# Re-budgeting the on-chip rings of the DLRM tower kernel (activations, PSUM banks, products, z), with a new side-job schedule, paired quad sums and a pipelined last tower

A Trainium2 kernel in raw Bass, reviewed for correctness before it was run.

## The reference

~~~python
import numpy as np
import jax
import jax.numpy as jnp
def _softmax(x, axis=-1):
    return jax.nn.softmax(x, axis=axis)
def _gelu(x):
    return jax.nn.gelu(x, approximate=True)
def _silu(x):
    return jax.nn.silu(x)
def _sigmoid(x):
    return jax.nn.sigmoid(x)
def _layernorm(x, axis=-1, eps=1e-05):
    m = jnp.mean(x, axis=axis, keepdims=True)
    v = jnp.var(x, axis=axis, keepdims=True)
    return (x - m) / jnp.sqrt(v + eps)
def _scatter_add(tgt, idx, src, axis=0):
    return tgt.at[idx].add(src)
def _segment_sum(src, seg, n):
    return jax.ops.segment_sum(src, seg, n)
kernel_name = 'mk_dlrm_tower_d1_rec_r8_ef8a60'
def setup_inputs(seed: int=0):
    np.random.seed(seed)
    _w = jnp.asarray
    def _rec_inputs():
        import jax
        import jax.numpy as jnp
        _tk = jax.random.key(seed)
        dense_ctx = jax.random.normal(jax.random.fold_in(_tk, 190), (2048, 16), jnp.float32)
        ids = jnp.stack([jax.random.randint(jax.random.fold_in(_tk, 200 + f), (2048,), 0, v, jnp.int32) for f, v in enumerate([125000, 12500, 12500, 1250, 1250, 125000, 12500, 12500, 1000, 125000, 12500, 12500, 1000, 1000, 1250, 12500, 1000, 12500, 1250, 1000, 1000, 1250, 1000, 1250, 1000, 1250, 1000, 1000, 1000, 1250, 1250, 1000])], axis=1)
        tbl_0 = 0.05 * jax.random.normal(jax.random.fold_in(_tk, 500 + 0), (125000, 64), jnp.float32)
        tbl_1 = 0.05 * jax.random.normal(jax.random.fold_in(_tk, 500 + 1), (12500, 64), jnp.float32)
        tbl_2 = 0.05 * jax.random.normal(jax.random.fold_in(_tk, 500 + 2), (12500, 64), jnp.float32)
        tbl_3 = 0.05 * jax.random.normal(jax.random.fold_in(_tk, 500 + 3), (1250, 64), jnp.float32)
        tbl_4 = 0.05 * jax.random.normal(jax.random.fold_in(_tk, 500 + 4), (1250, 64), jnp.float32)
        tbl_5 = 0.05 * jax.random.normal(jax.random.fold_in(_tk, 500 + 5), (125000, 64), jnp.float32)
        tbl_6 = 0.05 * jax.random.normal(jax.random.fold_in(_tk, 500 + 6), (12500, 64), jnp.float32)
        tbl_7 = 0.05 * jax.random.normal(jax.random.fold_in(_tk, 500 + 7), (12500, 64), jnp.float32)
        tbl_8 = 0.05 * jax.random.normal(jax.random.fold_in(_tk, 500 + 8), (1000, 64), jnp.float32)
        tbl_9 = 0.05 * jax.random.normal(jax.random.fold_in(_tk, 500 + 9), (125000, 64), jnp.float32)
        tbl_10 = 0.05 * jax.random.normal(jax.random.fold_in(_tk, 500 + 10), (12500, 64), jnp.float32)
        tbl_11 = 0.05 * jax.random.normal(jax.random.fold_in(_tk, 500 + 11), (12500, 64), jnp.float32)
        tbl_12 = 0.05 * jax.random.normal(jax.random.fold_in(_tk, 500 + 12), (1000, 64), jnp.float32)
        tbl_13 = 0.05 * jax.random.normal(jax.random.fold_in(_tk, 500 + 13), (1000, 64), jnp.float32)
        tbl_14 = 0.05 * jax.random.normal(jax.random.fold_in(_tk, 500 + 14), (1250, 64), jnp.float32)
        tbl_15 = 0.05 * jax.random.normal(jax.random.fold_in(_tk, 500 + 15), (12500, 64), jnp.float32)
        tbl_16 = 0.05 * jax.random.normal(jax.random.fold_in(_tk, 500 + 16), (1000, 64), jnp.float32)
        tbl_17 = 0.05 * jax.random.normal(jax.random.fold_in(_tk, 500 + 17), (12500, 64), jnp.float32)
        tbl_18 = 0.05 * jax.random.normal(jax.random.fold_in(_tk, 500 + 18), (1250, 64), jnp.float32)
        tbl_19 = 0.05 * jax.random.normal(jax.random.fold_in(_tk, 500 + 19), (1000, 64), jnp.float32)
        tbl_20 = 0.05 * jax.random.normal(jax.random.fold_in(_tk, 500 + 20), (1000, 64), jnp.float32)
        tbl_21 = 0.05 * jax.random.normal(jax.random.fold_in(_tk, 500 + 21), (1250, 64), jnp.float32)
        tbl_22 = 0.05 * jax.random.normal(jax.random.fold_in(_tk, 500 + 22), (1000, 64), jnp.float32)
        tbl_23 = 0.05 * jax.random.normal(jax.random.fold_in(_tk, 500 + 23), (1250, 64), jnp.float32)
        tbl_24 = 0.05 * jax.random.normal(jax.random.fold_in(_tk, 500 + 24), (1000, 64), jnp.float32)
        tbl_25 = 0.05 * jax.random.normal(jax.random.fold_in(_tk, 500 + 25), (1250, 64), jnp.float32)
        tbl_26 = 0.05 * jax.random.normal(jax.random.fold_in(_tk, 500 + 26), (1000, 64), jnp.float32)
        tbl_27 = 0.05 * jax.random.normal(jax.random.fold_in(_tk, 500 + 27), (1000, 64), jnp.float32)
        tbl_28 = 0.05 * jax.random.normal(jax.random.fold_in(_tk, 500 + 28), (1000, 64), jnp.float32)
        tbl_29 = 0.05 * jax.random.normal(jax.random.fold_in(_tk, 500 + 29), (1250, 64), jnp.float32)
        tbl_30 = 0.05 * jax.random.normal(jax.random.fold_in(_tk, 500 + 30), (1250, 64), jnp.float32)
        tbl_31 = 0.05 * jax.random.normal(jax.random.fold_in(_tk, 500 + 31), (1000, 64), jnp.float32)
        _rk = jax.random.fold_in(_tk, 7)
        W_top1 = 0.0441942 * jax.random.normal(jax.random.fold_in(_tk, 801), (512, 512), jnp.float32)
        W_top2 = 0.0441942 * jax.random.normal(jax.random.fold_in(_tk, 802), (512, 256), jnp.float32)
        W_top3 = 0.0625 * jax.random.normal(jax.random.fold_in(_tk, 803), (256, 1), jnp.float32)
        b_top1 = jnp.zeros((512,), jnp.float32)
        b_top2 = jnp.zeros((256,), jnp.float32)
        return (dense_ctx, ids, tbl_0, tbl_1, tbl_2, tbl_3, tbl_4, tbl_5, tbl_6, tbl_7, tbl_8, tbl_9, tbl_10, tbl_11, tbl_12, tbl_13, tbl_14, tbl_15, tbl_16, tbl_17, tbl_18, tbl_19, tbl_20, tbl_21, tbl_22, tbl_23, tbl_24, tbl_25, tbl_26, tbl_27, tbl_28, tbl_29, tbl_30, tbl_31, W_top1, b_top1, W_top2, b_top2, W_top3)
    dense_ctx, ids, tbl_0, tbl_1, tbl_2, tbl_3, tbl_4, tbl_5, tbl_6, tbl_7, tbl_8, tbl_9, tbl_10, tbl_11, tbl_12, tbl_13, tbl_14, tbl_15, tbl_16, tbl_17, tbl_18, tbl_19, tbl_20, tbl_21, tbl_22, tbl_23, tbl_24, tbl_25, tbl_26, tbl_27, tbl_28, tbl_29, tbl_30, tbl_31, W_top1, b_top1, W_top2, b_top2, W_top3 = _rec_inputs()
    def _L0_rec_setup():
        import jax, jax.numpy as jnp
        import numpy as np
        B, F, E = (512, 32, 64)
        P = F * (F - 1) // 2
        key = jax.random.key(seed)
        k1, k2 = jax.random.split(key)
        x = jax.random.normal(k1, (B, F, E), dtype=jnp.float32)
        kernel = jax.random.normal(k2, (E, P, E), dtype=jnp.float32) * 0.05
        return {'x': x, 'kernel': kernel}
    _L0_rec_all = _L0_rec_setup()
    _L0_rec_in = {k: v for k, v in _L0_rec_all.items() if k in ('kernel',)}
    del _L0_rec_all
    return {'dense_ctx': dense_ctx, 'ids': ids, 'tbl_0': tbl_0, 'tbl_1': tbl_1, 'tbl_2': tbl_2, 'tbl_3': tbl_3, 'tbl_4': tbl_4, 'tbl_5': tbl_5, 'tbl_6': tbl_6, 'tbl_7': tbl_7, 'tbl_8': tbl_8, 'tbl_9': tbl_9, 'tbl_10': tbl_10, 'tbl_11': tbl_11, 'tbl_12': tbl_12, 'tbl_13': tbl_13, 'tbl_14': tbl_14, 'tbl_15': tbl_15, 'tbl_16': tbl_16, 'tbl_17': tbl_17, 'tbl_18': tbl_18, 'tbl_19': tbl_19, 'tbl_20': tbl_20, 'tbl_21': tbl_21, 'tbl_22': tbl_22, 'tbl_23': tbl_23, 'tbl_24': tbl_24, 'tbl_25': tbl_25, 'tbl_26': tbl_26, 'tbl_27': tbl_27, 'tbl_28': tbl_28, 'tbl_29': tbl_29, 'tbl_30': tbl_30, 'tbl_31': tbl_31, 'W_top1': W_top1, 'b_top1': b_top1, 'W_top2': W_top2, 'b_top2': b_top2, 'W_top3': W_top3, 'L0_rec_kernel': _L0_rec_in['kernel']}
def reference(dense_ctx, ids, tbl_0, tbl_1, tbl_2, tbl_3, tbl_4, tbl_5, tbl_6, tbl_7, tbl_8, tbl_9, tbl_10, tbl_11, tbl_12, tbl_13, tbl_14, tbl_15, tbl_16, tbl_17, tbl_18, tbl_19, tbl_20, tbl_21, tbl_22, tbl_23, tbl_24, tbl_25, tbl_26, tbl_27, tbl_28, tbl_29, tbl_30, tbl_31, W_top1, b_top1, W_top2, b_top2, W_top3, L0_rec_kernel):
    import jax
    import jax.numpy as jnp
    def _L0_rec_ref(x, kernel):
        import jax, jax.numpy as jnp
        import numpy as np
        B, F, E = (512, 32, 64)
        P = F * (F - 1) // 2
        nf = x.shape[1]
        row_idx, col_idx = np.triu_indices(nf, k=1)
        p = x[:, row_idx, :]
        q = x[:, col_idx, :]
        kp = jnp.einsum('bpe,fpe,bpf->bp', p, kernel, q)
        return kp
    e = jnp.stack([tbl_0[ids[:, 0]], tbl_1[ids[:, 1]], tbl_2[ids[:, 2]], tbl_3[ids[:, 3]], tbl_4[ids[:, 4]], tbl_5[ids[:, 5]], tbl_6[ids[:, 6]], tbl_7[ids[:, 7]], tbl_8[ids[:, 8]], tbl_9[ids[:, 9]], tbl_10[ids[:, 10]], tbl_11[ids[:, 11]], tbl_12[ids[:, 12]], tbl_13[ids[:, 13]], tbl_14[ids[:, 14]], tbl_15[ids[:, 15]], tbl_16[ids[:, 16]], tbl_17[ids[:, 17]], tbl_18[ids[:, 18]], tbl_19[ids[:, 19]], tbl_20[ids[:, 20]], tbl_21[ids[:, 21]], tbl_22[ids[:, 22]], tbl_23[ids[:, 23]], tbl_24[ids[:, 24]], tbl_25[ids[:, 25]], tbl_26[ids[:, 26]], tbl_27[ids[:, 27]], tbl_28[ids[:, 28]], tbl_29[ids[:, 29]], tbl_30[ids[:, 30]], tbl_31[ids[:, 31]]], axis=1)
    z = _L0_rec_ref(e, L0_rec_kernel)
    z = z.reshape(z.shape[0], -1)
    h = jnp.concatenate([z, dense_ctx], axis=1)
    h = jnp.maximum(h @ W_top1 + b_top1, 0.0)
    h = jnp.maximum(h @ W_top2 + b_top2, 0.0)
    y = h @ W_top3
    return y
_drawn_inputs = setup_inputs
def setup_inputs(seed=0):
    import zlib
    import numpy as np
    out = dict(_drawn_inputs(seed))
    spreads = {'b_top1': (0.0, 0.1), 'b_top2': (0.0, 0.1)}
    factors = {'tbl_0': 6.413,
     'tbl_1': 5.931,
     'tbl_2': 5.79,
     'tbl_3': 5.841,
     'tbl_4': 4.74,
     'tbl_5': 6.029,
     'tbl_6': 5.631,
     'tbl_7': 5.011,
     'tbl_8': 5.646,
     'tbl_9': 5.807,
     'tbl_10': 5.564,
     'tbl_11': 5.427,
     'tbl_12': 5.258,
     'tbl_13': 5.173,
     'tbl_14': 5.735,
     'tbl_15': 5.652,
     'tbl_16': 5.334,
     'tbl_17': 5.952,
     'tbl_18': 5.013,
     'tbl_19': 5.405,
     'tbl_20': 5.226,
     'tbl_21': 5.622,
     'tbl_22': 5.976,
     'tbl_23': 5.897,
     'tbl_24': 5.938,
     'tbl_25': 5.478,
     'tbl_26': 5.614,
     'tbl_27': 5.534,
     'tbl_28': 5.855,
     'tbl_29': 5.589,
     'tbl_30': 5.66,
     'tbl_31': 6.04}
    for name, (base, spread) in spreads.items():
        noise = np.random.default_rng([zlib.crc32(name.encode()), seed]).standard_normal(out[name].shape)
        drawn = base * np.exp(spread * noise) if base else spread * noise
        out[name] = jnp.asarray(drawn.astype(out[name].dtype))
    for name, factor in factors.items():
        out[name] = (out[name] * factor).astype(out[name].dtype)
    return out
~~~

## The kernel before

This version passed the check below.

~~~python
from contextlib import ExitStack
import concourse.bass as bass
from concourse import mybir
F32 = mybir.dt.float32
I32 = mybir.dt.int32
ALU = mybir.AluOpType
ACT = mybir.ActivationFunctionType
B, F, E = 2048, 32, 64
DENSE, H1, H2 = 16, 512, 256
P = 128
N = 512
CHUNKS = B // N
TILES = N // P
PAIRS = F // 2
ROW_RING = 4
SPECIALS = PAIRS // 4
def duo_list():
    duos = []
    for q in range(1, PAIRS):
        own = [("block", s, q) for s in range(q)]
        if q % 4 == 3:
            at = len(own) if q < PAIRS - 1 else 8
            own.insert(at, ("special", q // 4, None))
        duos += own
    return duos
DUO = duo_list()
DUOS = len(DUO)
QUADS = DUOS // 2
FIRST_DUO = {q: DUO.index(("block", 0, q)) for q in range(1, PAIRS)}
SPECIAL_DUO = {u: DUO.index(("special", u, None)) for u in range(SPECIALS)}
Z_QUADS = P // 8
Z_BANKS = -(-QUADS // Z_QUADS)
SUM_ROWS = 2 * (QUADS - (Z_BANKS - 1) * Z_QUADS)
PIECES = [(0, 4)] + [(d, d + 8) for d in range(4, DUOS, 8)]
def field_pair(duo, bank, half):
    kind, s, q = duo
    if kind == "block":
        return 2 * q + bank, 2 * s + half
    a, b, c, d = range(4 * s, 4 * s + 4)
    if bank:
        return (2 * b + 1, 2 * b) if half else (2 * a + 1, 2 * a)
    return (2 * c, 2 * c + 1) if half else (2 * d, 2 * d + 1)
def z_rows():
    rows, dense = [], 0
    for kb in range(Z_BANKS):
        for r in range(P):
            column_tile, s, half = r // 32, r % 32 // 2, r % 2
            quad = kb * Z_QUADS + s
            if quad < QUADS:
                duo = DUO[2 * quad + column_tile // 2]
                rows.append(tuple(sorted(field_pair(duo, column_tile % 2, half))))
            else:
                rows.append(dense)
                dense += 1
    return rows
def side_schedule():
    before = {(c, d): [] for c in range(CHUNKS) for d in range(DUOS)}
    for c in range(CHUNKS):
        for q in range(PAIRS):
            if c == 0:
                at = 0 if q < 2 else max(0, min(FIRST_DUO[q] - 2, 30 + 6 * (q - 8) if q > 7 else DUOS))
                before[0, at - at % 2].append(("turn", 0, q))
            elif q < 8:
                d = 80 + 6 * q if c == 1 else 62 + 7 * q
                before[c - 1, d - d % 2].append(("turn", c, q))
            else:
                d = 4 + 7 * (q - 8)
                before[c, d - d % 2].append(("turn", c, q))
    for c in range(CHUNKS - 1):
        for n in range(4):
            before[c + 1, 6 + 6 * n].append(("layer1", c, n))
        for n in range(2):
            before[c + 1, 34 + 6 * n].append(("layer2", c, n))
        before[c + 1, 46].append(("layer3", c, 0))
    after = [("layer1", CHUNKS - 1, n) for n in range(4)] + [("layer2", CHUNKS - 1, n) for n in range(2)]
    after.append(("layer3", CHUNKS - 1, 0))
    return before, after
SIDE_BEFORE, SIDE_AFTER = side_schedule()
SIDE_ORDER = [job for c in range(CHUNKS) for d in range(DUOS) for job in SIDE_BEFORE[c, d]] + SIDE_AFTER
SIDE = {job: k for k, job in enumerate(SIDE_ORDER)}
def dlrm_tower(nc, ids, tables, pair_kernel, dense, w1, b1, w2, b2, w3, out):
    with ExitStack() as ctx:
        def psum(name, shape):
            return ctx.enter_context(nc.psum_tensor(name, shape, F32))
        def sem(name):
            return ctx.enter_context(nc.semaphore(name))
        def sb(name, shape, dt=F32):
            return ctx.enter_context(nc.sbuf_tensor(name, shape, dt))
        kernel_sb = sb("kernel_sb", [P, DUOS, 2 * E])
        xt = sb("xt", [P, 2, PAIRS, N])
        special = sb("special", [P, 2, 2, N])
        rows = sb("rows", [P, ROW_RING, TILES, 2, E])
        products = sb("products", [P, 4, 2, N])
        z_sb = sb("z_sb", [P, 2, Z_BANKS, N])
        w1_sb = sb("w1_sb", [P, 4, H1])
        w2_sb = sb("w2_sb", [P, 4, H2])
        w3_sb = sb("w3_sb", [P, 2, 32])
        b1_sb = sb("b1_sb", [P, 4])
        b2_sb = sb("b2_sb", [P, 2])
        h1_sb = sb("h1_sb", [P, 4, N])
        h2_sb = sb("h2_sb", [P, 2, N])
        y_sb = sb("y_sb", [P, N])
        idx = sb("idx", [P, CHUNKS, TILES, F], I32)
        identity = sb("identity", [P, P])
        selector = sb("selector", [P, 62])
        y_ps = [psum(f"y_ps{i}", [P, 2, N]) for i in range(2)]
        sum_ps = [psum(f"sum_ps{i}", [P, N]) for i in range(2)]
        side_ps = [psum(f"side_ps{i}", [P, N]) for i in range(2)]
        ids_landed = [sem(f"ids_landed{i}") for i in range(2)]
        rows_landed = [sem(f"rows_landed{i}") for i in range(ROW_RING)]
        identity_cleared = sem("identity_cleared")
        identity_made = sem("identity_made")
        selector_cleared = sem("selector_cleared")
        selector_made = sem("selector_made")
        kernel_landed = [sem(f"kernel_landed{i}") for i in range(len(PIECES))]
        weights_landed = sem("weights_landed")
        dense_landed = [sem(f"dense_landed{c}") for c in range(CHUNKS)]
        side_ready = sem("side_ready")
        side_kept = sem("side_kept")
        special_kept = sem("special_kept")
        duo_ready = sem("duo_ready")
        duo_multiplied = sem("duo_multiplied")
        quad_summed = sem("quad_summed")
        bank_kept = sem("bank_kept")
        out_written = sem("out_written")
        LAST_BANK = Z_BANKS - 1
        def banks_kept(c, kb):
            return c * (Z_BANKS + 3) + (kb + 1 if kb < LAST_BANK else Z_BANKS + 3)
        block = ctx.enter_context(nc.Block())
        @block.gpsimd
        def _(pool):
            nc.gpsimd.memset(identity[:], 0.0).then_inc(identity_cleared, 1)
            pool.wait_ge(identity_cleared, 1)
            nc.gpsimd.affine_select(out=identity[:], in_=identity[:], compare_op=ALU.not_equal, fill=1.0, base=0,
                                    pattern=[[-1, P]], channel_multiplier=1).then_inc(identity_made, 1)
            for c in range(CHUNKS):
                if c < 2:
                    pool.wait_ge(ids_landed[c], 16)
                for q in range(PAIRS):
                    slot = q % ROW_RING
                    if c or q >= ROW_RING:
                        before = c * PAIRS + q - ROW_RING
                        pool.wait_ge(side_ready, SIDE["turn", before // PAIRS, before % PAIRS] + 1)
                    for h in range(2):
                        j = 2 * q + h
                        for t in range(TILES):
                            pool.indirect_dma_start(rows[:, slot, t, h, :], None, tables[j],
                                                    bass.IndirectOffsetOnAxis(ap=idx[:, c, t, j:j + 1], axis=0)
                                                    ).then_inc(rows_landed[slot], 16)
        @block.sync
        def _(sp):
            sp.dma_start(idx[:, 0], ids[:, 0]).then_inc(ids_landed[0], 16)
            for p, (lo, hi) in enumerate(PIECES):
                sp.dma_start(kernel_sb[:, lo:hi, :], pair_kernel[:, lo:hi, :]).then_inc(kernel_landed[p], 16)
                if p == 3:
                    sp.dma_start(idx[:, 1:], ids[:, 1:]).then_inc(ids_landed[1], 16)
            for dst, src in ((w1_sb, w1), (w2_sb, w2), (w3_sb, w3), (b1_sb, b1), (b2_sb, b2)):
                sp.dma_start(dst[:], src).then_inc(weights_landed, 16)
            def place_dense(c):
                for g in range(4):
                    sp.dma_start(z_sb[32 * g + SUM_ROWS:32 * g + 32, c % 2, LAST_BANK, :],
                                 dense[4 * g:4 * g + 4, c * N:c * N + N]).then_inc(dense_landed[c], 16)
            place_dense(0)
            place_dense(1)
            for c in range(CHUNKS):
                if c + 2 < CHUNKS:
                    sp.wait_ge(side_ready, SIDE["layer1", c, 3] + 1)
                    place_dense(c + 2)
                sp.wait_ge(side_kept, SIDE["layer3", c, 0] + 1)
                sp.dma_start(out[:, c * N:c * N + N], y_sb[32 * c:32 * c + 1, :]).then_inc(out_written, 16)
            sp.wait_ge(out_written, CHUNKS * 16)
        @block.tensor
        def _(pe):
            def turn(c, q):
                k = SIDE["turn", c, q]
                pe.wait_ge(rows_landed[q % ROW_RING], (c * (PAIRS // ROW_RING) + q // ROW_RING + 1) * 2 * TILES * 16)
                if k >= 2:
                    pe.wait_ge(side_kept, k - 1)
                for t in range(TILES):
                    last = nc.tensor.transpose(side_ps[k % 2][:, t * P:(t + 1) * P],
                                               rows[:, q % ROW_RING, t].rearrange("p h e -> p (h e)"), identity[:])
                last.then_inc(side_ready, 1)
            def layer1(c, n):
                k = SIDE["layer1", c, n]
                if n == 0:
                    pe.wait_ge(bank_kept, banks_kept(c, LAST_BANK))
                    pe.wait_ge(dense_landed[c], 4 * 16)
                    if c == 0:
                        pe.wait_ge(weights_landed, 5 * 16)
                pe.wait_ge(side_kept, k - 1)
                for kb in range(4):
                    last = nc.tensor.matmul(side_ps[k % 2][:], w1_sb[:, kb, n * P:n * P + P], z_sb[:, c % 2, kb, :],
                                            start=(kb == 0), stop=(kb == 3))
                last.then_inc(side_ready, 1)
            def layer2(c, n):
                k = SIDE["layer2", c, n]
                pe.wait_ge(side_kept, max(k - 1, SIDE["layer1", c, 3] + 1))
                for kb in range(4):
                    last = nc.tensor.matmul(side_ps[k % 2][:], w2_sb[:, kb, n * P:n * P + P], h1_sb[:, kb, :],
                                            start=(kb == 0), stop=(kb == 3))
                last.then_inc(side_ready, 1)
            def layer3(c):
                k = SIDE["layer3", c, 0]
                pe.wait_ge(side_kept, max(k - 1, SIDE["layer2", c, 1] + 1))
                for kb in range(2):
                    last = nc.tensor.matmul(side_ps[k % 2][32 * c:32 * c + 32, :], w3_sb[:, kb, :], h2_sb[:, kb, :],
                                            start=(kb == 0), stop=(kb == 1))
                last.then_inc(side_ready, 1)
            def side(job):
                kind, c, n = job
                if kind == "turn":
                    turn(c, n)
                elif kind == "layer1":
                    layer1(c, n)
                elif kind == "layer2":
                    layer2(c, n)
                else:
                    layer3(c)
            def bilinear(c, d):
                g = c * DUOS + d
                if g >= 2:
                    pe.wait_ge(duo_multiplied, g - 1)
                kind, s, q = DUO[d]
                y, x = y_ps[g % 2], xt[:, c % 2]
                low, high = slice(0, E), slice(E, P)
                if kind == "block":
                    nc.tensor.matmul(y[:, 0, :], kernel_sb[low, d, :], x[low, q, :], start=True, stop=True)
                    last = nc.tensor.matmul(y[:, 1, :], kernel_sb[high, d, :], x[high, q, :], start=True, stop=True)
                else:
                    nc.tensor.matmul(y[low, 0, :], kernel_sb[low, d, low], x[low, 4 * s + 3, :], start=True, stop=True)
                    nc.tensor.matmul(y[low, 1, :], kernel_sb[high, d, low], x[high, 4 * s, :], start=True, stop=True)
                    nc.tensor.matmul(y[high, 0, :], kernel_sb[low, d, high], x[low, 4 * s + 2, :], start=True, stop=True)
                    last = nc.tensor.matmul(y[high, 1, :], kernel_sb[high, d, high], x[high, 4 * s + 1, :],
                                            start=True, stop=True)
                last.then_inc(duo_ready, 1)
            def add_up(c, quad):
                g = c * QUADS + quad
                pe.wait_ge(duo_multiplied, 2 * g + 2)
                kb, s = quad // Z_QUADS, quad % Z_QUADS
                if s == 0 and c * Z_BANKS + kb >= 2:
                    free = c * Z_BANKS + kb - 2
                    pe.wait_ge(bank_kept, banks_kept(free // Z_BANKS, free % Z_BANKS))
                for m in range(4):
                    last = nc.tensor.matmul(sum_ps[kb % 2][32 * m:32 * m + 32, :], selector[:, 30 - 2 * s:62 - 2 * s],
                                            products[:, (2 * g + m // 2) % 4, m % 2, :],
                                            start=(s == 0), stop=(s == Z_QUADS - 1 or quad == QUADS - 1))
                last.then_inc(quad_summed, 1)
            pe.wait_ge(identity_made, 1)
            pe.wait_ge(selector_made, 2)
            for c in range(CHUNKS):
                stored, pieces = 0, 0
                for d in range(DUOS):
                    for job in SIDE_BEFORE[c, d]:
                        side(job)
                    kind, s, q = DUO[d]
                    need = SIDE["turn", c, q if kind == "block" else 4 * s + 3] + 1
                    if need > stored:
                        stored = need
                        pe.wait_ge(side_kept, stored)
                    if c == 0 and pieces < len(PIECES) and PIECES[pieces][0] == d:
                        pe.wait_ge(kernel_landed[pieces], 16)
                        pieces += 1
                    bilinear(c, d)
                    if d % 2 and d > 2:
                        add_up(c, d // 2 - 1)
                    elif d == 1 and c:
                        add_up(c - 1, QUADS - 1)
            add_up(CHUNKS - 1, QUADS - 1)
            for job in SIDE_AFTER:
                side(job)
        @block.scalar
        def _(act):
            def copy(dst, src):
                return nc.scalar.activation(dst, src, ACT.Copy)
            def store(c, q):
                k = SIDE["turn", c, q]
                if c >= 2 and q == 0:
                    act.wait_ge(duo_multiplied, (c - 1) * DUOS)
                act.wait_ge(side_ready, k + 1)
                copy(xt[:, c % 2, q, :], side_ps[k % 2][:]).then_inc(side_kept, 1)
            def keep1(c, n):
                k = SIDE["layer1", c, n]
                if c == 0 and n == 0:
                    act.wait_ge(weights_landed, 5 * 16)
                act.wait_ge(side_ready, k + 1)
                nc.scalar.activation(h1_sb[:, n, :], side_ps[k % 2][:], ACT.Relu,
                                     bias=b1_sb[:, n:n + 1]).then_inc(side_kept, 1)
            def keep2(c, n):
                k = SIDE["layer2", c, n]
                act.wait_ge(side_ready, k + 1)
                nc.scalar.activation(h2_sb[:, n, :], side_ps[k % 2][:], ACT.Relu,
                                     bias=b2_sb[:, n:n + 1]).then_inc(side_kept, 1)
            def keep3(c):
                k = SIDE["layer3", c, 0]
                act.wait_ge(side_ready, k + 1)
                copy(y_sb[32 * c:32 * c + 32, :], side_ps[k % 2][32 * c:32 * c + 32, :]).then_inc(side_kept, 1)
            def keep(job):
                kind, c, n = job
                if kind == "turn":
                    store(c, n)
                elif kind == "layer1":
                    keep1(c, n)
                elif kind == "layer2":
                    keep2(c, n)
                else:
                    keep3(c)
            def special_slots(c, u):
                n = c * SPECIALS + u
                if n >= 2:
                    before = n - 2
                    act.wait_ge(duo_multiplied, before // SPECIALS * DUOS + SPECIAL_DUO[before % SPECIALS] + 1)
                act.wait_ge(side_kept, SIDE["turn", c, 4 * u + 3] + 1)
                low, high, x = slice(0, E), slice(E, P), xt[:, c % 2]
                copy(special[low, u % 2, 1, :], x[low, 4 * u, :]).then_inc(special_kept, 1)
                copy(special[high, u % 2, 1, :], x[low, 4 * u + 1, :]).then_inc(special_kept, 1)
                copy(special[high, u % 2, 0, :], x[high, 4 * u + 2, :]).then_inc(special_kept, 1)
                copy(special[low, u % 2, 0, :], x[high, 4 * u + 3, :]).then_inc(special_kept, 1)
            def copy_bank(c, kb):
                act.wait_ge(quad_summed, c * QUADS + min(Z_QUADS * (kb + 1), QUADS))
                if c >= 2 and kb == 0:
                    act.wait_ge(side_ready, SIDE["layer1", c - 2, 3] + 1)
                if kb < LAST_BANK:
                    copy(z_sb[:, c % 2, kb, :], sum_ps[kb % 2][:]).then_inc(bank_kept, 1)
                else:
                    for g in range(4):
                        part = slice(32 * g, 32 * g + SUM_ROWS)
                        copy(z_sb[part, c % 2, kb, :], sum_ps[kb % 2][part, :]).then_inc(bank_kept, 1)
            for c in range(CHUNKS):
                for d in range(DUOS):
                    for job in SIDE_BEFORE[c, d]:
                        keep(job)
                        if c == 0 and job[0] == "turn" and job[1] == 0 and job[2] % 4 == 3:
                            special_slots(0, job[2] // 4)
                    for u in range(SPECIALS):
                        if c and d == max(0, SPECIAL_DUO[u] - 14):
                            special_slots(c, u)
                    if d % 2 and d > 2 and (d // 2) % Z_QUADS == 0:
                        copy_bank(c, d // 2 // Z_QUADS - 1)
                    if d == 1 and c:
                        copy_bank(c - 1, LAST_BANK)
            copy_bank(CHUNKS - 1, LAST_BANK)
            for job in SIDE_AFTER:
                keep(job)
        @block.vector
        def _(dve):
            nc.vector.memset(selector[:], 0.0).then_inc(selector_cleared, 1)
            dve.wait_ge(selector_cleared, 1)
            nc.vector.memset(selector[0:E, 30:31], 1.0).then_inc(selector_made, 1)
            nc.vector.memset(selector[E:P, 31:32], 1.0).then_inc(selector_made, 1)
            for c in range(CHUNKS):
                for d in range(DUOS):
                    g = c * DUOS + d
                    if g >= 4:
                        dve.wait_ge(quad_summed, g // 2 - 1)
                    dve.wait_ge(duo_ready, g + 1)
                    kind, s, q = DUO[d]
                    if kind == "block":
                        by = xt[:, c % 2, s, :].unsqueeze(1).to_broadcast([P, 2, N])
                    else:
                        dve.wait_ge(special_kept, 4 * (c * SPECIALS + s + 1))
                        by = special[:, s % 2]
                    nc.vector.tensor_tensor(products[:, g % 4], y_ps[g % 2][:], by, ALU.mult).then_inc(duo_multiplied, 1)
def kernel(**inputs):
    import numpy as np
    import concourse.bacc as bacc
    from concourse.bass_utils import run_bass_kernel_spmd
    pair_number = {}
    for i in range(F):
        for j in range(i + 1, F):
            pair_number[i, j] = len(pair_number)
    ids = np.ascontiguousarray(np.asarray(inputs["ids"]).reshape(CHUNKS, TILES, P, F).transpose(2, 0, 1, 3))
    by_pair = np.asarray(inputs["L0_rec_kernel"]).transpose(1, 0, 2)
    pair_kernel = np.empty((2, E, DUOS, 2, E), np.float32)
    for d, duo in enumerate(DUO):
        for bank in range(2):
            for half in range(2):
                moving, by = field_pair(duo, bank, half)
                own = by_pair[pair_number[by, moving]] if by < moving else by_pair[pair_number[moving, by]].T
                pair_kernel[bank, :, d, half, :] = own
    pair_kernel = pair_kernel.reshape(P, DUOS, 2 * E)
    pairs = len(pair_number)
    w1_rows = [pair_number[r] if isinstance(r, tuple) else pairs + r for r in z_rows()]
    w1 = np.ascontiguousarray(np.asarray(inputs["W_top1"])[w1_rows].reshape(4, P, H1).transpose(1, 0, 2))
    w2 = np.ascontiguousarray(np.asarray(inputs["W_top2"]).reshape(4, P, H2).transpose(1, 0, 2))
    w3 = np.ascontiguousarray(np.broadcast_to(np.asarray(inputs["W_top3"]).reshape(2, P).T[:, :, None], (P, 2, 32)))
    b1 = np.ascontiguousarray(np.asarray(inputs["b_top1"]).reshape(4, P).T)
    b2 = np.ascontiguousarray(np.asarray(inputs["b_top2"]).reshape(2, P).T)
    dense = np.ascontiguousarray(np.asarray(inputs["dense_ctx"]).T)
    arrays = {"ids": ids, "pair_kernel": pair_kernel, "dense": dense, "w1": w1, "b1": b1, "w2": w2, "b2": b2, "w3": w3}
    for f in range(F):
        arrays[f"tbl_{f}"] = np.ascontiguousarray(inputs[f"tbl_{f}"])
    nc = bacc.Bacc("TRN2", target_bir_lowering=False, num_devices=1)
    ap = {n: nc.dram_tensor(n + "_dram", a.shape, mybir.dt.from_np(a.dtype), kind="ExternalInput").ap()
          for n, a in arrays.items()}
    out = nc.dram_tensor("out_dram", (1, B), F32, kind="ExternalOutput").ap()
    dlrm_tower(nc, ap["ids"], [ap[f"tbl_{f}"] for f in range(F)], ap["pair_kernel"], ap["dense"], ap["w1"], ap["b1"],
               ap["w2"], ap["b2"], ap["w3"], out)
    r = run_bass_kernel_spmd(nc, [{n + "_dram": a for n, a in arrays.items()}], core_ids=[0])
    return r.results[0]["out_dram"].reshape(B, 1)
~~~

## The change

The change gives the bilinear stage three double-bank PSUM tiles instead of two and the products six slots instead of four, so that TensorE can run further ahead of VectorE. To pay for this it keeps one sum bank, one side bank, a single z buffer, and a 24-slot ring for the transposed embeddings. Quad sums are issued two at a time after every fourth duo, and side jobs are placed just after those sums. The last chunk's tower uses the idle bilinear banks, so its first layer starts before the last z bank is ready and its layers overlap with the evacuations.

~~~diff
--- before.py
+++ after.py
@@ -12,8 +12,11 @@
 CHUNKS = B // N
 TILES = N // P
 PAIRS = F // 2
 ROW_RING = 4
+XT_RING = 24
+Y_RING = 3
+PRODUCT_RING = 6
 SPECIALS = PAIRS // 4
 def duo_list():
     duos = []
     for q in range(1, PAIRS):
@@ -52,27 +55,29 @@
             else:
                 rows.append(dense)
                 dense += 1
     return rows
+def quads_after(d):
+    return (d // 2 - 2, d // 2 - 1) if d % 4 == 1 else ()
+def after_sums(d):
+    return d - (d - 2) % 4
 def side_schedule():
     before = {(c, d): [] for c in range(CHUNKS) for d in range(DUOS)}
     for c in range(CHUNKS):
         for q in range(PAIRS):
             if c == 0:
-                at = 0 if q < 2 else max(0, min(FIRST_DUO[q] - 2, 30 + 6 * (q - 8) if q > 7 else DUOS))
-                before[0, at - at % 2].append(("turn", 0, q))
+                at = 0 if q < 2 else FIRST_DUO[q] if q < 7 else after_sums(min(FIRST_DUO[q] - 4, 30 + 6 * (q - 8)))
+                before[0, at].append(("turn", 0, q))
             elif q < 8:
-                d = 80 + 6 * q if c == 1 else 62 + 7 * q
-                before[c - 1, d - d % 2].append(("turn", c, q))
+                before[c - 1, after_sums(82 + 6 * q if c == 1 else 66 + 7 * q)].append(("turn", c, q))
             else:
-                d = 4 + 7 * (q - 8)
-                before[c, d - d % 2].append(("turn", c, q))
+                before[c, after_sums(6 + 7 * (q - 8))].append(("turn", c, q))
     for c in range(CHUNKS - 1):
         for n in range(4):
-            before[c + 1, 6 + 6 * n].append(("layer1", c, n))
+            before[c + 1, after_sums(10 + 6 * n)].append(("layer1", c, n))
         for n in range(2):
-            before[c + 1, 34 + 6 * n].append(("layer2", c, n))
-        before[c + 1, 46].append(("layer3", c, 0))
+            before[c + 1, after_sums(38 + 8 * n)].append(("layer2", c, n))
+        before[c + 1, after_sums(60)].append(("layer3", c, 0))
     after = [("layer1", CHUNKS - 1, n) for n in range(4)] + [("layer2", CHUNKS - 1, n) for n in range(2)]
     after.append(("layer3", CHUNKS - 1, 0))
     return before, after
 SIDE_BEFORE, SIDE_AFTER = side_schedule()
@@ -86,13 +91,13 @@
             return ctx.enter_context(nc.semaphore(name))
         def sb(name, shape, dt=F32):
             return ctx.enter_context(nc.sbuf_tensor(name, shape, dt))
         kernel_sb = sb("kernel_sb", [P, DUOS, 2 * E])
-        xt = sb("xt", [P, 2, PAIRS, N])
+        xt = sb("xt", [P, XT_RING, N])
         special = sb("special", [P, 2, 2, N])
         rows = sb("rows", [P, ROW_RING, TILES, 2, E])
-        products = sb("products", [P, 4, 2, N])
-        z_sb = sb("z_sb", [P, 2, Z_BANKS, N])
+        products = sb("products", [P, PRODUCT_RING, 2, N])
+        z_sb = sb("z_sb", [P, Z_BANKS, N])
         w1_sb = sb("w1_sb", [P, 4, H1])
         w2_sb = sb("w2_sb", [P, 4, H2])
         w3_sb = sb("w3_sb", [P, 2, 32])
         b1_sb = sb("b1_sb", [P, 4])
@@ -102,11 +107,11 @@
         y_sb = sb("y_sb", [P, N])
         idx = sb("idx", [P, CHUNKS, TILES, F], I32)
         identity = sb("identity", [P, P])
         selector = sb("selector", [P, 62])
-        y_ps = [psum(f"y_ps{i}", [P, 2, N]) for i in range(2)]
-        sum_ps = [psum(f"sum_ps{i}", [P, N]) for i in range(2)]
-        side_ps = [psum(f"side_ps{i}", [P, N]) for i in range(2)]
+        y_ps = [psum(f"y_ps{i}", [P, 2, N]) for i in range(Y_RING)]
+        sum_ps = psum("sum_ps", [P, N])
+        side_ps = psum("side_ps", [P, N])
         ids_landed = [sem(f"ids_landed{i}") for i in range(2)]
         rows_landed = [sem(f"rows_landed{i}") for i in range(ROW_RING)]
         identity_cleared = sem("identity_cleared")
         identity_made = sem("identity_made")
@@ -123,8 +128,14 @@
         quad_summed = sem("quad_summed")
         bank_kept = sem("bank_kept")
         out_written = sem("out_written")
         LAST_BANK = Z_BANKS - 1
+        def x_of(c, q):
+            return xt[:, (c * PAIRS + q) % XT_RING]
+        def tower_bank(c, layer, n):
+            if c < CHUNKS - 1 or layer == 3:
+                return side_ps[:]
+            return y_ps[n // 2][:, n % 2] if layer == 1 else y_ps[2][:, n]
         def banks_kept(c, kb):
             return c * (Z_BANKS + 3) + (kb + 1 if kb < LAST_BANK else Z_BANKS + 3)
         block = ctx.enter_context(nc.Block())
         @block.gpsimd
@@ -157,54 +168,74 @@
             for dst, src in ((w1_sb, w1), (w2_sb, w2), (w3_sb, w3), (b1_sb, b1), (b2_sb, b2)):
                 sp.dma_start(dst[:], src).then_inc(weights_landed, 16)
             def place_dense(c):
                 for g in range(4):
-                    sp.dma_start(z_sb[32 * g + SUM_ROWS:32 * g + 32, c % 2, LAST_BANK, :],
+                    sp.dma_start(z_sb[32 * g + SUM_ROWS:32 * g + 32, LAST_BANK, :],
                                  dense[4 * g:4 * g + 4, c * N:c * N + N]).then_inc(dense_landed[c], 16)
             place_dense(0)
-            place_dense(1)
             for c in range(CHUNKS):
-                if c + 2 < CHUNKS:
+                if c + 1 < CHUNKS:
                     sp.wait_ge(side_ready, SIDE["layer1", c, 3] + 1)
-                    place_dense(c + 2)
+                    place_dense(c + 1)
                 sp.wait_ge(side_kept, SIDE["layer3", c, 0] + 1)
                 sp.dma_start(out[:, c * N:c * N + N], y_sb[32 * c:32 * c + 1, :]).then_inc(out_written, 16)
             sp.wait_ge(out_written, CHUNKS * 16)
         @block.tensor
         def _(pe):
             def turn(c, q):
                 k = SIDE["turn", c, q]
                 pe.wait_ge(rows_landed[q % ROW_RING], (c * (PAIRS // ROW_RING) + q // ROW_RING + 1) * 2 * TILES * 16)
-                if k >= 2:
-                    pe.wait_ge(side_kept, k - 1)
+                if k:
+                    pe.wait_ge(side_kept, k)
                 for t in range(TILES):
-                    last = nc.tensor.transpose(side_ps[k % 2][:, t * P:(t + 1) * P],
+                    last = nc.tensor.transpose(side_ps[:, t * P:(t + 1) * P],
                                                rows[:, q % ROW_RING, t].rearrange("p h e -> p (h e)"), identity[:])
                 last.then_inc(side_ready, 1)
             def layer1(c, n):
-                k = SIDE["layer1", c, n]
                 if n == 0:
                     pe.wait_ge(bank_kept, banks_kept(c, LAST_BANK))
                     pe.wait_ge(dense_landed[c], 4 * 16)
                     if c == 0:
                         pe.wait_ge(weights_landed, 5 * 16)
-                pe.wait_ge(side_kept, k - 1)
+                pe.wait_ge(side_kept, SIDE["layer1", c, n])
                 for kb in range(4):
-                    last = nc.tensor.matmul(side_ps[k % 2][:], w1_sb[:, kb, n * P:n * P + P], z_sb[:, c % 2, kb, :],
+                    last = nc.tensor.matmul(tower_bank(c, 1, n), w1_sb[:, kb, n * P:n * P + P], z_sb[:, kb, :],
                                             start=(kb == 0), stop=(kb == 3))
                 last.then_inc(side_ready, 1)
             def layer2(c, n):
-                k = SIDE["layer2", c, n]
-                pe.wait_ge(side_kept, max(k - 1, SIDE["layer1", c, 3] + 1))
+                pe.wait_ge(side_kept, SIDE["layer2", c, n])
                 for kb in range(4):
-                    last = nc.tensor.matmul(side_ps[k % 2][:], w2_sb[:, kb, n * P:n * P + P], h1_sb[:, kb, :],
+                    last = nc.tensor.matmul(tower_bank(c, 2, n), w2_sb[:, kb, n * P:n * P + P], h1_sb[:, kb, :],
                                             start=(kb == 0), stop=(kb == 3))
                 last.then_inc(side_ready, 1)
             def layer3(c):
-                k = SIDE["layer3", c, 0]
-                pe.wait_ge(side_kept, max(k - 1, SIDE["layer2", c, 1] + 1))
+                pe.wait_ge(side_kept, SIDE["layer3", c, 0])
                 for kb in range(2):
-                    last = nc.tensor.matmul(side_ps[k % 2][32 * c:32 * c + 32, :], w3_sb[:, kb, :], h2_sb[:, kb, :],
+                    last = nc.tensor.matmul(tower_bank(c, 3, 0)[32 * c:32 * c + 32, :], w3_sb[:, kb, :], h2_sb[:, kb, :],
+                                            start=(kb == 0), stop=(kb == 1))
+                last.then_inc(side_ready, 1)
+            def last_tower(c):
+                pe.wait_ge(side_kept, SIDE["layer1", c, 0])
+                pe.wait_ge(bank_kept, banks_kept(c, LAST_BANK - 1))
+                for n in range(4):
+                    for kb in range(LAST_BANK):
+                        nc.tensor.matmul(tower_bank(c, 1, n), w1_sb[:, kb, n * P:n * P + P], z_sb[:, kb, :],
+                                         start=(kb == 0), stop=False)
+                pe.wait_ge(bank_kept, banks_kept(c, LAST_BANK))
+                pe.wait_ge(dense_landed[c], 4 * 16)
+                for n in range(4):
+                    nc.tensor.matmul(tower_bank(c, 1, n), w1_sb[:, LAST_BANK, n * P:n * P + P], z_sb[:, LAST_BANK, :],
+                                     start=False, stop=True).then_inc(side_ready, 1)
+                for kb in range(4):
+                    pe.wait_ge(side_kept, SIDE["layer1", c, kb] + 1)
+                    for n in range(2):
+                        last = nc.tensor.matmul(tower_bank(c, 2, n), w2_sb[:, kb, n * P:n * P + P], h1_sb[:, kb, :],
+                                                start=(kb == 0), stop=(kb == 3))
+                        if kb == 3:
+                            last.then_inc(side_ready, 1)
+                for kb in range(2):
+                    pe.wait_ge(side_kept, SIDE["layer2", c, kb] + 1)
+                    last = nc.tensor.matmul(tower_bank(c, 3, 0)[32 * c:32 * c + 32, :], w3_sb[:, kb, :], h2_sb[:, kb, :],
                                             start=(kb == 0), stop=(kb == 1))
                 last.then_inc(side_ready, 1)
             def side(job):
                 kind, c, n = job
@@ -217,33 +248,33 @@
                 else:
                     layer3(c)
             def bilinear(c, d):
                 g = c * DUOS + d
-                if g >= 2:
-                    pe.wait_ge(duo_multiplied, g - 1)
+                if g >= Y_RING:
+                    pe.wait_ge(duo_multiplied, g - Y_RING + 1)
                 kind, s, q = DUO[d]
-                y, x = y_ps[g % 2], xt[:, c % 2]
+                y = y_ps[g % Y_RING]
                 low, high = slice(0, E), slice(E, P)
                 if kind == "block":
-                    nc.tensor.matmul(y[:, 0, :], kernel_sb[low, d, :], x[low, q, :], start=True, stop=True)
-                    last = nc.tensor.matmul(y[:, 1, :], kernel_sb[high, d, :], x[high, q, :], start=True, stop=True)
+                    nc.tensor.matmul(y[:, 0, :], kernel_sb[low, d, :], x_of(c, q)[low, :], start=True, stop=True)
+                    last = nc.tensor.matmul(y[:, 1, :], kernel_sb[high, d, :], x_of(c, q)[high, :], start=True, stop=True)
                 else:
-                    nc.tensor.matmul(y[low, 0, :], kernel_sb[low, d, low], x[low, 4 * s + 3, :], start=True, stop=True)
-                    nc.tensor.matmul(y[low, 1, :], kernel_sb[high, d, low], x[high, 4 * s, :], start=True, stop=True)
-                    nc.tensor.matmul(y[high, 0, :], kernel_sb[low, d, high], x[low, 4 * s + 2, :], start=True, stop=True)
-                    last = nc.tensor.matmul(y[high, 1, :], kernel_sb[high, d, high], x[high, 4 * s + 1, :],
+                    nc.tensor.matmul(y[low, 0, :], kernel_sb[low, d, low], x_of(c, 4 * s + 3)[low, :], start=True, stop=True)
+                    nc.tensor.matmul(y[low, 1, :], kernel_sb[high, d, low], x_of(c, 4 * s)[high, :], start=True, stop=True)
+                    nc.tensor.matmul(y[high, 0, :], kernel_sb[low, d, high], x_of(c, 4 * s + 2)[low, :], start=True, stop=True)
+                    last = nc.tensor.matmul(y[high, 1, :], kernel_sb[high, d, high], x_of(c, 4 * s + 1)[high, :],
                                             start=True, stop=True)
                 last.then_inc(duo_ready, 1)
             def add_up(c, quad):
                 g = c * QUADS + quad
                 pe.wait_ge(duo_multiplied, 2 * g + 2)
                 kb, s = quad // Z_QUADS, quad % Z_QUADS
-                if s == 0 and c * Z_BANKS + kb >= 2:
-                    free = c * Z_BANKS + kb - 2
+                if s == 0 and c * Z_BANKS + kb >= 1:
+                    free = c * Z_BANKS + kb - 1
                     pe.wait_ge(bank_kept, banks_kept(free // Z_BANKS, free % Z_BANKS))
                 for m in range(4):
-                    last = nc.tensor.matmul(sum_ps[kb % 2][32 * m:32 * m + 32, :], selector[:, 30 - 2 * s:62 - 2 * s],
-                                            products[:, (2 * g + m // 2) % 4, m % 2, :],
+                    last = nc.tensor.matmul(sum_ps[32 * m:32 * m + 32, :], selector[:, 30 - 2 * s:62 - 2 * s],
+                                            products[:, (2 * g + m // 2) % PRODUCT_RING, m % 2, :],
                                             start=(s == 0), stop=(s == Z_QUADS - 1 or quad == QUADS - 1))
                 last.then_inc(quad_summed, 1)
             pe.wait_ge(identity_made, 1)
             pe.wait_ge(selector_made, 2)
@@ -260,41 +291,42 @@
                     if c == 0 and pieces < len(PIECES) and PIECES[pieces][0] == d:
                         pe.wait_ge(kernel_landed[pieces], 16)
                         pieces += 1
                     bilinear(c, d)
-                    if d % 2 and d > 2:
-                        add_up(c, d // 2 - 1)
-                    elif d == 1 and c:
-                        add_up(c - 1, QUADS - 1)
+                    for quad in quads_after(d):
+                        if quad >= 0:
+                            add_up(c, quad)
+                        elif c:
+                            add_up(c - 1, QUADS + quad)
+            add_up(CHUNKS - 1, QUADS - 2)
             add_up(CHUNKS - 1, QUADS - 1)
-            for job in SIDE_AFTER:
-                side(job)
+            last_tower(CHUNKS - 1)
         @block.scalar
         def _(act):
             def copy(dst, src):
                 return nc.scalar.activation(dst, src, ACT.Copy)
             def store(c, q):
                 k = SIDE["turn", c, q]
-                if c >= 2 and q == 0:
-                    act.wait_ge(duo_multiplied, (c - 1) * DUOS)
+                if c * PAIRS + q >= XT_RING:
+                    act.wait_ge(duo_multiplied, ((c * PAIRS + q - XT_RING) // PAIRS + 1) * DUOS)
                 act.wait_ge(side_ready, k + 1)
-                copy(xt[:, c % 2, q, :], side_ps[k % 2][:]).then_inc(side_kept, 1)
+                copy(x_of(c, q), side_ps[:]).then_inc(side_kept, 1)
             def keep1(c, n):
                 k = SIDE["layer1", c, n]
                 if c == 0 and n == 0:
                     act.wait_ge(weights_landed, 5 * 16)
                 act.wait_ge(side_ready, k + 1)
-                nc.scalar.activation(h1_sb[:, n, :], side_ps[k % 2][:], ACT.Relu,
+                nc.scalar.activation(h1_sb[:, n, :], tower_bank(c, 1, n), ACT.Relu,
                                      bias=b1_sb[:, n:n + 1]).then_inc(side_kept, 1)
             def keep2(c, n):
                 k = SIDE["layer2", c, n]
                 act.wait_ge(side_ready, k + 1)
-                nc.scalar.activation(h2_sb[:, n, :], side_ps[k % 2][:], ACT.Relu,
+                nc.scalar.activation(h2_sb[:, n, :], tower_bank(c, 2, n), ACT.Relu,
                                      bias=b2_sb[:, n:n + 1]).then_inc(side_kept, 1)
             def keep3(c):
                 k = SIDE["layer3", c, 0]
                 act.wait_ge(side_ready, k + 1)
-                copy(y_sb[32 * c:32 * c + 32, :], side_ps[k % 2][32 * c:32 * c + 32, :]).then_inc(side_kept, 1)
+                copy(y_sb[32 * c:32 * c + 32, :], tower_bank(c, 3, 0)[32 * c:32 * c + 32, :]).then_inc(side_kept, 1)
             def keep(job):
                 kind, c, n = job
                 if kind == "turn":
                     store(c, n)
@@ -309,23 +341,23 @@
                 if n >= 2:
                     before = n - 2
                     act.wait_ge(duo_multiplied, before // SPECIALS * DUOS + SPECIAL_DUO[before % SPECIALS] + 1)
                 act.wait_ge(side_kept, SIDE["turn", c, 4 * u + 3] + 1)
-                low, high, x = slice(0, E), slice(E, P), xt[:, c % 2]
-                copy(special[low, u % 2, 1, :], x[low, 4 * u, :]).then_inc(special_kept, 1)
-                copy(special[high, u % 2, 1, :], x[low, 4 * u + 1, :]).then_inc(special_kept, 1)
-                copy(special[high, u % 2, 0, :], x[high, 4 * u + 2, :]).then_inc(special_kept, 1)
-                copy(special[low, u % 2, 0, :], x[high, 4 * u + 3, :]).then_inc(special_kept, 1)
+                low, high = slice(0, E), slice(E, P)
+                copy(special[low, u % 2, 1, :], x_of(c, 4 * u)[low, :]).then_inc(special_kept, 1)
+                copy(special[high, u % 2, 1, :], x_of(c, 4 * u + 1)[low, :]).then_inc(special_kept, 1)
+                copy(special[high, u % 2, 0, :], x_of(c, 4 * u + 2)[high, :]).then_inc(special_kept, 1)
+                copy(special[low, u % 2, 0, :], x_of(c, 4 * u + 3)[high, :]).then_inc(special_kept, 1)
             def copy_bank(c, kb):
                 act.wait_ge(quad_summed, c * QUADS + min(Z_QUADS * (kb + 1), QUADS))
-                if c >= 2 and kb == 0:
-                    act.wait_ge(side_ready, SIDE["layer1", c - 2, 3] + 1)
+                if c and kb == 0:
+                    act.wait_ge(side_ready, SIDE["layer1", c - 1, 3] + 1)
                 if kb < LAST_BANK:
-                    copy(z_sb[:, c % 2, kb, :], sum_ps[kb % 2][:]).then_inc(bank_kept, 1)
+                    copy(z_sb[:, kb, :], sum_ps[:]).then_inc(bank_kept, 1)
                 else:
                     for g in range(4):
                         part = slice(32 * g, 32 * g + SUM_ROWS)
-                        copy(z_sb[part, c % 2, kb, :], sum_ps[kb % 2][part, :]).then_inc(bank_kept, 1)
+                        copy(z_sb[part, kb, :], sum_ps[part, :]).then_inc(bank_kept, 1)
             for c in range(CHUNKS):
                 for d in range(DUOS):
                     for job in SIDE_BEFORE[c, d]:
                         keep(job)
@@ -333,12 +365,13 @@
                             special_slots(0, job[2] // 4)
                     for u in range(SPECIALS):
                         if c and d == max(0, SPECIAL_DUO[u] - 14):
                             special_slots(c, u)
-                    if d % 2 and d > 2 and (d // 2) % Z_QUADS == 0:
-                        copy_bank(c, d // 2 // Z_QUADS - 1)
-                    if d == 1 and c:
-                        copy_bank(c - 1, LAST_BANK)
+                    for quad in quads_after(d):
+                        if quad >= 0 and quad % Z_QUADS == Z_QUADS - 1:
+                            copy_bank(c, quad // Z_QUADS)
+                        elif quad == -1 and c:
+                            copy_bank(c - 1, LAST_BANK)
             copy_bank(CHUNKS - 1, LAST_BANK)
             for job in SIDE_AFTER:
                 keep(job)
         @block.vector
@@ -349,18 +382,18 @@
             nc.vector.memset(selector[E:P, 31:32], 1.0).then_inc(selector_made, 1)
             for c in range(CHUNKS):
                 for d in range(DUOS):
                     g = c * DUOS + d
-                    if g >= 4:
-                        dve.wait_ge(quad_summed, g // 2 - 1)
+                    if g >= PRODUCT_RING:
+                        dve.wait_ge(quad_summed, (g - PRODUCT_RING) // 2 + 1)
                     dve.wait_ge(duo_ready, g + 1)
                     kind, s, q = DUO[d]
                     if kind == "block":
-                        by = xt[:, c % 2, s, :].unsqueeze(1).to_broadcast([P, 2, N])
+                        by = x_of(c, s).unsqueeze(1).to_broadcast([P, 2, N])
                     else:
                         dve.wait_ge(special_kept, 4 * (c * SPECIALS + s + 1))
                         by = special[:, s % 2]
-                    nc.vector.tensor_tensor(products[:, g % 4], y_ps[g % 2][:], by, ALU.mult).then_inc(duo_multiplied, 1)
+                    nc.vector.tensor_tensor(products[:, g % PRODUCT_RING], y_ps[g % Y_RING][:], by, ALU.mult).then_inc(duo_multiplied, 1)
 def kernel(**inputs):
     import numpy as np
     import concourse.bacc as bacc
     from concourse.bass_utils import run_bass_kernel_spmd
~~~

## The check

The check is the build for the chip, then a run in the instruction-level simulator with its race detector on. The run must end, and the outputs must be finite and agree with the reference within bounds. The ways it can end:

A. it passes
B. a data race: two accesses to the same memory (SBUF, PSUM or DRAM) that nothing orders, a PSUM bank conflict among them
C. a semaphore race: a wait that different increments can meet, or an increment or clear that is not ordered with a wait and can change what the wait sees
D. deadlock or hang: instructions wait on each other for ever, whether the build finds the cycle, the simulator stops, or the run times out
E. NaN or inf turns up in an output or on the way
F. wrong values: finite, but they differ from the reference by more than the check allows
G. a read of memory that was never written or still holds another tile's data, or an access out of bounds
H. the build refuses the kernel: no space, an operand or instruction that the hardware rules do not allow, or a check of the builder such as low-precision accumulation
I. the chip stops the program with an error

## The review, before the run

Constants: 124 duos and 62 quads per chunk, 4 z banks, `SUM_ROWS` 28, 92 side jobs.

**Space.** PSUM takes 3×2 banks for `y_ps`, one for `sum_ps` and one for `side_ps`: exactly 8. SBUF comes to about 187 KiB per partition, against about 203 KiB before. The Trainium skill's page "SBUF — State Buffer" gives about 208 KiB usable.

**Schedule.** `after_sums` rounds down to d ≡ 2 mod 4. In chunk 0, turns 0 to 15 land at 0, 0, 1, 3, 7, 11, 16, 18, 26, 34, 42, 46, 54, 58, 66, 70. Each is at or before its `FIRST_DUO`. The largest key is 122, for turn (1,7). Later chunks place turns 8 to 15 at 6 to 54, before duo 30 and after. Turns stay in (c, q) order, so the gather ring's waits remain monotonic.

**`side_ps`, one bank.** Outside the last tower, job k on TensorE waits `side_kept >= k`. ScalarE keeps job k after `side_ready >= k+1`. Each job increments each semaphore once, so a single bank is safe.

**`xt` ring.** Pair index i = 16c+q overwrites i−24. `store` waits for every duo of the old pair's chunk: (1,8) waits 124, (2,0) waits 124, (2,8) and (3,0) wait 248, (3,8) waits 372. That covers the TensorE, VectorE and special-copy readers. (1,8) sits at duo 6 of chunk 1, after quads 60 and 61 of chunk 0, so the wait can be met.

**`y_ps`.** Duo g waits `duo_multiplied >= g-2`, which means duo g−3 has been read. This matches a ring of three.

**`products`.** VectorE waits `(g - PRODUCT_RING) // 2 + 1`, the quad of duo g−6. Deadlock is the main risk here because sums come only at d%4==1. Just before such a duo g, sums reach duo g−6. The bilinear step needs g−3 multiplied, hence g−9 summed. `add_up` needs g−2 multiplied, hence g−8 summed. Both hold. At the end, duo 495 needs 245 quads and 246 have been summed.

**Quad coverage.** d=5 sums quads 0 and 1, and d=121 sums 58 and 59. d=1 of the next chunk, or the tail calls, sums 60 and 61.

**`sum_ps`, one bank.** Quads 15, 31 and 47 finish at d=33, 65 and 97, where `copy_bank` runs. The next `s == 0` comes at d=37, 69 and 101 and waits `banks_kept(free)`. Across chunks, the last copy is at d=1 and quad 0 at d=5. The counts are 3+4=7 per chunk, matching `banks_kept`.

**`z_sb`, one copy.** `copy_bank(c, 0)` waits `SIDE["layer1", c - 1, 3] + 1`. That job is issued at d=26 and the copy at d=33, so the order is feasible. `place_dense(c + 1)` waits for layer1(c,3), with a separate semaphore per chunk.

**Special slots.** They run at d=0, 15, 54 and 102 for c≥1. The turns they need are stored earlier, and the reuse waits name duos already issued.

**Last tower.** This deserves the least trust, because it reuses `y_ps` and bypasses `side`.
- `add_up(CHUNKS - 1, QUADS - 1)` waits `duo_multiplied >= 496`, so VectorE has finished with every `y_ps` bank.
- The four open layer-1 groups lie in four different banks. The Trainium skill's page "PSUM — Partial Sum Buffer" says a start clears bits only in its own bank and quadrants, so no group loses its bits.
- `side_ready` goes 86 to 89 for layer 1, 90 and 91 for layer 2, and 92 for layer 3. This is the order of `SIDE_AFTER`, which ScalarE follows.
- Layer 2 waits per `kb` for `h1_sb`, and layer 3 per `kb` for `h2_sb`. ScalarE reads one bank while TensorE writes another.
- The first layer-1 pass needs only banks 0 to 2 (`banks_kept` 24). ScalarE copies bank 3 without needing the tower, so there is no cycle.

**Other.** `h1_sb` and `h2_sb` reuse follows from ordered `side_ready` counts. Each compute semaphore has one incrementing engine, and multi-DMA semaphores are waited at full totals. Indexing shapes match the old views. Arithmetic and accumulation order are unchanged, so numerics hold.

A 91%, B 3%, C 1%, D 2%, E 0.5%, F 1%, G 0.5%, H 0.7%, I 0.3%.

Forecast: A

## The result

The version passed the check. It also gave the right result on a Trainium2 chip.

## An earlier try

An earlier version of this change deadlocked:

~~~text
DeadlockException: Deadlock detected!
simulate(): machine quiescent with 42 timeline(s) still parked — deadlock:
  core 0 I-1685: parked on SemWait { wait: SyncWait { sync_type: semaphore, id: 131, ant_name: Some("side_ready"), wait_mode: sem_ge_imm, wait_value: Some(33), wait_reg: None }, receive_overhead_ns: 0 }
  core 0 I-2820: parked on DeviceAcquire { device: Engine { engine: PE, component: WAIT_STAGE }, role: OTHER, parts: DeviceParts { mask: 65535, mode: 0 } }
  core 0 I-2820: parked on SemWait { wait: SyncWait { sync_type: semaphore, id: 132, ant_name: Some("side_kept"), wait_mode: sem_ge_imm, wait_value: Some(32), wait_reg: None }, receive_overhead_ns: 29 }
  core 0 I-2821: parked on DeviceAcquire { device: Engine { engine: PE, component: WAIT_STAGE }, role: OTHER, parts: DeviceParts { mask: 65535, mode: 0 } }
  core 0 I-2822: parked on DeviceAcquire { device: Engine { engine: PE, component: WAIT_STAGE }, role: OTHER, parts: DeviceParts { mask: 65535, mode: 0 } }
  core 0 I-2823: parked on DeviceAcquire { device: Engine { engine: PE, component: WAIT_STAGE }, role: OTHER, parts: DeviceParts { mask: 65535, mode: 0 } }
[cut]
~~~

From that version to this one:

~~~diff
--- before.py
+++ after.py
@@ -73,9 +73,9 @@
                 before[c, after_sums(6 + 7 * (q - 8))].append(("turn", c, q))
     for c in range(CHUNKS - 1):
         for n in range(4):
-            before[c + 1, after_sums(10 + 8 * n)].append(("layer1", c, n))
+            before[c + 1, after_sums(10 + 6 * n)].append(("layer1", c, n))
         for n in range(2):
-            before[c + 1, after_sums(44 + 8 * n)].append(("layer2", c, n))
+            before[c + 1, after_sums(38 + 8 * n)].append(("layer2", c, n))
         before[c + 1, after_sums(60)].append(("layer3", c, 0))
     after = [("layer1", CHUNKS - 1, n) for n in range(4)] + [("layer2", CHUNKS - 1, n) for n in range(2)]
     after.append(("layer3", CHUNKS - 1, 0))
~~~

## Which parts matter

Each of these was run through the same check:

- the change without its part at lines 221 to 280 (from `if g >= 2:`) of the kernel before: was refused by the build ("IndexError: too many indices for AP: access pattern is 2-dimensional, but 3 were indexed /   line 428, in kernel: dlrm_tower(nc, ap["ids"], [ap[f"tbl_{f}"] for f in range(F)], ap["pair_kernel"], ap["dense"], ap["w1"], ap["b1"], /   line 182, in dlrm_tower: @block.tensor")
- the change without its part at lines 286 to 323 (from `nc.scalar.activation(h1_sb[:, n, :], side_ps[k % 2][:], ACT.Relu,`) of the kernel before: was refused by the build ("IndexError: too many indices for AP: access pattern is 2-dimensional, but 3 were indexed /   line 429, in kernel: dlrm_tower(nc, ap["ids"], [ap[f"tbl_{f}"] for f in range(F)], ap["pair_kernel"], ap["dense"], ap["w1"], ap["b1"], /   line 303, in dlrm_tower: @block.scalar")

## Why

The place that proved risky is the single z buffer. With one copy of `z_sb`, ScalarE may not overwrite bank 0 with the next chunk's sums until layer 1 of the previous chunk has read it. `copy_bank` therefore holds `act.wait_ge(side_ready, SIDE["layer1", c - 1, 3] + 1)`. The wait can only be met if TensorE can issue that job without anything ScalarE does after the copy.

**The earlier try.** It placed layer 1 at `after_sums(10 + 8 * n)`, which gives duos 10, 18, 26 and 34. Chunk 0 holds side jobs 0 to 23. Chunk 1 then runs turn 8 as job 24 at duo 6, and turn 9 and layer 1 part 0 as jobs 25 and 26 at duo 10. Jobs 27 and 28 fall at duo 18, and 29 and 30 at duo 26. At duo 34 come turn (1,12) as job 31 and layer 1 part 3 of chunk 0 as job 32.

- ScalarE, in code order: keep job 30 at duo 26, `copy_bank(1, 0)` at duo 33 waiting for `side_ready` 33, then keep job 31 at duo 34.
- TensorE, in code order: quads 14 and 15 at duo 33, job 31 at duo 34, then job 32 waiting for `side_kept` 32.

Job 32 needs job 31 kept, which lies behind the copy. The copy needs job 32 finished. The printed TensorE park on `side_kept` 32 is exactly this wait. Since job 31 had already waited for 31, the count stood at 31.

The printed `side_ready` 33 line names no engine. The sync queue's wait before `place_dense(1)` has the same value, so that line alone does not identify the copy, and the rest of the output is cut. The copy follows from code order: it holds ScalarE's only waits between keeping job 30 and keeping job 31.

**This version.** `10 + 6 * n` gives duos 10, 14, 22 and 26. Layer 1 part 3 of chunk 0 is job 31 at duo 26, and the copy at duo 33 waits for `side_ready` 32. ScalarE has already passed `keep1` of that job, which waited for the same 32. The same positions apply in every later chunk. The two changed schedule lines are the only difference shown between a deadlock and a pass. The layer 2 line moved as well, and no run separates the two.

**Other places, by counting.**
- `side_ps` is one bank. Outside the last tower, each job k above 0 that writes it waits until `side_kept` is at least k, so the previous evacuation is complete. Keeping the old `k - 1` would let TensorE write while ScalarE reads (not run).
- `y_ps` is a ring of three. `pe.wait_ge(duo_multiplied, g - Y_RING + 1)` means duo g−3 has been read.
- `products` is a ring of six with sums in pairs. Before a summing duo g, sums reach duo g−6, while the pending multiply of g−2 needs only g−8. A ring of four would need g−6 summed and would leave no spare pair (not run).
- `xt`: turn (1,8) overwrites pair (0,0) and waits for 124 multiplies. Turn (3,8) waits for 372.
- The last tower writes `y_ps` only after `add_up` has waited for 496 multiplies. Its four open layer 1 groups lie in four different banks.

The two runs with a part left out were refused with an IndexError, since old three-index views met the new two-dimensional `xt` slice. They show that the parts share a layout and decide nothing about ordering.

## On a chip

The skill's PSUM page says a start flag that clears another group's bits gives wrong numbers with no error, so the interleaved groups of `last_tower` are worth a chip run; by the code each open group has its own bank. The chip run shown gave the right result. It shows nothing about speed, nor that every possible interleaving was met.

## The review in hindsight

The forecast was right. The deciding step was under `z_sb`: "That job is issued at d=26 and the copy at d=33, so the order is feasible." The earlier try put that same job at duo 34 and deadlocked, so comparing these two positions was the comparison that mattered.

The printed runs do not bear out the ranking. The review said the last tower "deserves the least trust", and gave the single `z_sb` with its side-job positions three sentences. It stopped at the two duo numbers. Numbering the jobs (30 and 31 at duo 26) would have shown that ScalarE had already waited for the same `side_ready` value in `keep1`, and that moving the job past duo 33, behind a turn in the same slot, would close a cycle.

The product-ring argument (g−9 and g−8 needed, g−6 summed) was worked out properly and agrees with the pass.

## What to carry to other kernels

When a double buffer becomes a single one, list for each in-order engine where the freeing job and the overwriting copy stand in code order. The freeing job must not depend on anything the copying engine does after the copy. Number the jobs and put real semaphore values on both waits: here moving the layer 1 and layer 2 positions by a few duos was the whole difference between a deadlock and a pass. A wait value in a deadlock report may belong to several engines, so identify the waiter by code order.
